# A change to a kernel

A Trainium2 kernel in raw Bass. Each change is traced through the code before it is run; then its result is given, and at the end why.

## The kernel

This version passes the check below. Parts that the changes do not touch are left out, as marked.

~~~python
from contextlib import ExitStack
import numpy as np
import concourse.bass as bass
from concourse import mybir
ALU = mybir.AluOpType
ACT = mybir.ActivationFunctionType
F32 = mybir.dt.float32
BF16 = mybir.dt.bfloat16
AX_X = mybir.AxisListType.X
P = 128
BANK = 512
LN_EPS = 1e-5
DA_EPS = float(np.float32(1e-6))
DELTA_HI = 1e18
INV_GUARD = 1e-18
Y_CAP = 1e18
def adaln_mamba_moe(nc, x, W_val, W_gate, taps, W_BC, W_deltaT, delta_base, W_tau, A_log, W_out, gate_W, W1, b1, W2, b2,
                    route_scale, cT, wmod, ident, onehot, earlier, out):
    NB, L, D = x.shape
    G = D // P
    N = A_log.shape[1]
    T = BANK
    TPB = T // P
    TB = 2 * T
    NQ = NB * L // T
    NK = NQ // 2
    NU = NK * G
    NC = NU * N
    QPB = L // T
    E = gate_W.shape[1]
    EX = E + 1
    HID = W1.shape[3]
    HT = HID // P
    MODS = wmod.shape[1] // D
    M_SA, M_CA, M_GA, M_SB, M_CB, M_GB = range(6)
    WIN = 2 * N
    BROW = 64
    AW = 3 * G
    GROUPS = ((0, 1, 2), (3, 4, 5), (6, 7, 8))
    x_flat = x.rearrange("b l d -> (b l) d")
    out_flat = out.rearrange("b l d -> (b l) d")
    def dram(name, shape, dt=F32):
        return nc.dram_tensor(name, shape, dt).ap()
# ... lines 44 to 56 left out
    with ExitStack() as ctx:
        ctx.enter_context(nc.allow_non_contiguous_dma(reason="tables and slices of blocks"))
        def sb(name, shape, dt=F32):
            return ctx.enter_context(nc.sbuf_tensor(name, shape, dt))
        def sem(name):
            return ctx.enter_context(nc.semaphore(name))
        def ge(eng, s, value):
            if value > 0:
                eng.wait_ge(s, value)
        ps = ctx.enter_context(nc.psum_tensor("ps", [P, 8, BANK], F32))
        JOB_BANK, JOB_BANKS, X_BANK = 0, 4, 4
# ... lines 68 to 90 left out
        gy = sb("gy", [P, TB])
# ... lines 92 to 122 left out
        def flat(ap):
            return ap.rearrange("p a b -> p (a b)")
        gT = bct[0:EX, :]
# ... lines 126 to 138 left out
        def col(b, m, g):
            return modc[:, m * G + g, b:b + 1]
# ... lines 141 to 144 left out
        wval = flat(uu[:])
        halo = gy[:, 0:G * 2 * NQ].rearrange("p (g i) -> p g i", g=G)
        hx = hs[:, 0, 0:D]
        mrow = w2r[:].rearrange("p e h d -> p (e h) d")
# ... lines 149 to 156 left out
        NH = 2 * NQ
# ... lines 158 to 167 left out
        LOADS = 10
        with nc.Block() as block:
# ... lines 170 to 204 left out
            def _(act):
                act.wait_ge(ld_c, 32)
                nc.scalar.activation(csilu, cs, ACT.Silu).then_inc(silu_done, 1)
                for g in range(G):
                    ins = nc.scalar.activation(absA[:, :, g], alog[:, g, :], ACT.Exp)
                ins.then_inc(a_done, 1)
                act.wait_ge(halo_c, 1)
                act.wait_ge(halo_v, 2)
                nc.scalar.activation(hspread[:, 0:1], hmom[:, 1:2], ACT.Sqrt, bias=consts[0:NH, 0:1]).then_inc(halo_sq, 1)
                act.wait_ge(wdt_mm, 1)
                for i in range(G):
                    nc.scalar.activation(wdt[:, i, :], ps[:, i, :], ACT.Identity).then_inc(wdt_ev, 1)
# ... lines 217 to 257 left out
            def _(dve):
                v = nc.vector
                count = [0]
                def done(ins):
                    count[0] += 1
                    ins.then_inc(setup_v, 1)
# ... lines 264 to 273 left out
                dve.wait_ge(mod_mm, 1)
                for m, add in enumerate((0.0, 1.0, 0.0, 0.0, 1.0, 0.0)):
                    done(v.tensor_scalar(mrow[0:NB, m, :], ps[0:NB, m, :], add, None, ALU.add))
                dve.wait_ge(setup_v, 6)
                for i, m in enumerate((M_GA, M_GB)):
# ... lines 279 to 281 left out
                for i in range(2):
                    done(v.tensor_scalar(signs[0:NB, i, :], signs[0:NB, i, :], -1.0, None, ALU.add))
                    done(v.tensor_scalar(mags[0:NB, i, :], mags[0:NB, i, :], 0.25, None, ALU.max))
                dve.wait_ge(setup_v, 14)
                v.tensor_tensor(mrow[0:NB, M_GB, :], signs[0:NB, 1, :], mags[0:NB, 1, :], ALU.mult).then_inc(rows_v, 1)
# ... lines 287 to 289 left out
                dve.wait_ge(a_done, 1)
                done(v.tensor_scalar(negA[:], absA, -1.0, None, ALU.mult))
                done(v.tensor_scalar(halfA[:], absA, 0.5, None, ALU.mult))
                done(v.tensor_scalar(inv_kappa[:], absA, 1.0 / DA_EPS, None, ALU.mult))
                done(v.reciprocal(coef[:], absA))
                dve.wait_ge(setup_v, count[0])
# ... lines 296 to 299 left out
                dve.wait_ge(setup_v, count[0])
                done(v.tensor_scalar(delta_lo[:], delta_lo[:], 1.0 / Y_CAP, None, ALU.mult))
                dve.wait_ge(mod_t, 1)
                done(v.tensor_copy(flat(modc[:]), ps[:, 7, 0:MODS * G * NB]))
                dve.wait_ge(setup_v, count[0])
                dve.wait_ge(halo_mm, 1)
                n = 4
                for step_, (m, op) in enumerate(((M_CA, ALU.mult), (M_SA, ALU.add))):
                    if step_:
                        dve.wait_ge(halo_v, n)
# ... lines 310 to 331 left out
        B_ld = [sem("B_loaded_0"), sem("B_loaded_1")]
        us_ld, nr_ln, nr_exp, nr_product, nr_minus, nrd_done = (
            sem("u_loaded"), sem("nrd_ln"), sem("nrd_exp"), sem("nrd_product"), sem("nrd_minus"), sem("nrd_done"))
        gate_ld, gy_st = sem("gate_loaded"), sem("gated_y_stored")
# ... lines 336 to 359 left out
        w2_ld = [sem(f"w2_loaded_{i}") for i in range(3)]
        mm_out, mm_t2, mm_log, mm_gT, mm_w1, mm_w2 = (
            sem("mm_out"), sem("mm_t2"), sem("mm_log"), sem("mm_gT"), sem("mm_w1"), sem("mm_w2"))
        ev_out, ev_t2, ev_log, ev_gT, ev_w1, ev_w2 = (
            sem("ev_out"), sem("ev_t2"), sem("ev_log"), sem("ev_gT"), sem("ev_w1"), sem("ev_w2"))
        f_dga, f_stat, f_sqrt, f_rstd, f_xn, f_top, f_gates, gelu_done, gated_hid = (
            sem("f_diagonal"), sem("f_stats"), sem("f_sqrt"), sem("f_rstd"), sem("f_normalized"), sem("f_top_steps"),
            sem("f_gates"), sem("gelu_done"), sem("gated_hidden"))
        NF = 6
        NS = len(stage)
        fold_ld, fold_st = [sem(f"fold_loaded_{i}") for i in range(NS)], [sem(f"fold_stored_{i}") for i in range(NS)]
        fold_rows, fold_done, fold_b2, fold_b2st = sem("fold_rows"), sem("fold_done"), sem("fold_b2"), sem("fold_b2_stored")
        def fold_src(i):
            b, j = divmod(i, NF)
            if j == 0:
                return W_out, woutg_d[b], G
            lo, hi = 2 * (j - 1), min(2 * j, EX)
            return (W2[lo:hi].rearrange("e p h d -> p e h d"), w2g_d[b, lo:hi].rearrange("e p h d -> p e h d"), HT * (hi - lo))
        def has(q):
            return 0 <= q < NQ
        def aw_consumed(i):
            q, j = divmod(i, AW)
            return (mm_gate, mm_val, mm_p)[j // G], G * q + j % G + 1
        def carries(c):
            u = unit(c)
            kept = L // TB - 1
            whole, part = divmod(u // G, L // TB)
            return whole * kept * G * N + part * G * N + c % (G * N) + 1
        def adds(c):
            return (N - 1) * (c // N) + c % N
        def unit(c):
            return c // N
        def hid_free(q, e):
            return 12 * q + (0, 0, 0, 0, 4, 4, 4, 8, 8)[e]
        WINDOWS = range(-3, NQ + 3)
        def sync_slot(sp, H, r):
            c = WIN * H + r
            qa, qn, qf, qp = H + 2, H + 3, H - 2, H - 3
            def load_aw(q, j):
                if not has(q):
# ... lines 400 to 411 left out
            def load_w1(q, e):
                q, e = q + e // EX, e % EX
                if not has(q):
                    return
                i = EX * q + e
                ge(sp, mm_w1, 2 * (i - 1))
                sp.dma_start(w1r[:, i % 2], W1[e]).then_inc(w1_ld[i % 2], 16)
            def load_w2(q, grp):
                if not has(q):
                    return
                ge(sp, mm_w2, 12 * q + 4 * grp)
                if grp == 0:
                    sp.wait_ge(mm_out, 4 * (q + 1))
                for e in GROUPS[grp]:
                    sp.dma_start(w2r[:, e % 3], w2g_d[q // QPB, e]).then_inc(w2_ld[e % 3], 16)
            def load_gate_row(q, e):
                if not has(q):
                    return
                if e < 2:
                    sp.wait_ge(g_st, 16 * (q + 1))
                ge(sp, gated_hid, 8 * q + e - 1)
                sp.dma_start(gbc[:, e % 2, :], g_d[q, e, :].partition_broadcast(P)).then_inc(gb_ld[e % 2], 16)
            def store_half(dst, q, g0, g1, src):
                return sp.dma_start(dst[q // 2, g0:g1, :, (q % 2) * T:(q % 2 + 1) * T].rearrange("g p t -> p g t"), src)
# ... lines 436 to 441 left out
            def load_unit(u):
                k, g = divmod(u, G)
                if g == 0:
                    sp.wait_ge(st_delta, 64 * (k + 1))
                ge(sp, abar_done, N * (u - 1))
                sp.dma_start(delta[:, u % 2, :], delta_d[k, g]).then_inc(u_ld[u % 2], 16)
            if r in (1, 17) and 0 <= c // N + 1 < NU and (c // N + 1) % G:
                load_unit(c // N + 1)
            if r == 21 and H % 2 and 0 <= (H + 1) // 2 < NK:
                load_unit(G * ((H + 1) // 2))
            if r in (14, 30) and 0 <= c // N + 1 < NU:
                u = c // N + 1
                if u % G == 0:
                    sp.wait_ge(st_u, 32 * (u // G + 1))
                ge(sp, uB_done, N * u)
                sp.dma_start(us[:], u_d[u // G, u % G]).then_inc(us_ld, 16)
            if r == 24 and H % 2 and 0 <= (H + 1) // 2 < NK:
                k = (H + 1) // 2
                sp.wait_ge(st_b, 16 * (2 * k + 2))
                ge(sp, B_ready, G * N * (k - 1))
                lo = BROW * (k % 2)
                sp.dma_start(Brow[lo:lo + 3 * N, :], b_d[k].rearrange("j n t -> (j n) t")).then_inc(B_ld[k % 2], 16)
            if r in (3, 19) and 0 <= c // N - 1 < NU:
                u = c // N - 1
                sp.wait_ge(y_gated, u + 1)
                sp.dma_start(gy_d[u // G, u % G], gy[:]).then_inc(gy_st, 16)
            if r in (10, 26) and 0 <= c // N < NU:
                u = c // N
                ge(sp, gy_st, 16 * u)
                if u + 1 < NU:
                    sp.wait_ge(nr_minus, u + 2)
                    sp.wait_ge(nrd_done, u + 2)
                if u % G == 0:
                    sp.wait_ge(st_gate, 16 * (2 * (u // G) + 2))
                sp.dma_start(gy[:], gate_d[u // G, u % G]).then_inc(gate_ld, 16)
            if r == 0:
                load_aw(qa, 10)
# ... lines 479 to 489 left out
            if r == 5:
                if has(qa):
                    sp.wait_ge(silu_g, qa + 1)
                    store_half(gate_d, qa, 0, G, xa[:]).then_inc(st_gate, 16)
                    store_half(u_d, qa, 0, G, uu[:]).then_inc(st_u, 16)
                if has(qp):
                    sp.wait_ge(ev_w2, 12 * (qp + 1))
                    sp.dma_start(out_flat[qp * T:(qp + 1) * T, :].rearrange("(t p) d -> p t d", p=P), x1[:]).then_inc(out_st, 16)
                if has(qf):
                    k, half = divmod(qf, 2)
# ... lines 500 to 502 left out
                    sp.dma_start(gyin, gy_d[k, :, :, half * T:(half + 1) * T].rearrange("g p t -> p g t")).then_inc(gy_ld, 16)
                    ge(sp, mm_w2, 12 * qf)
                    sp.dma_start(wout, woutg_d[qf // QPB]).then_inc(wo_ld, 16)
                    if qf % QPB == 0:
                        sp.dma_start(b2g[:], b2g_d[qf // QPB]).then_inc(b2_ld, 16)
            if r == 6:
                load_aw(qn, 0)
                load_aw(qn, 1)
            if r == 6 and has(qf):
                ge(sp, out_st, 16 * qf)
                sp.dma_start(x1[:], x_flat[qf * T:(qf + 1) * T, :].rearrange("(t p) d -> p t d", p=P)).then_inc(x1_ld, 16)
            if r == 11 and has(qn):
                ge(sp, a_log1p, 2 * qn - 1)
                sp.dma_start(xa[:], x_flat[qn * T:(qn + 1) * T, :].rearrange("(t p) d -> p t d", p=P)).then_inc(ax_ld, 16)
            if r == 9:
                load_w2(qf, 0)
            if r == 10 and has(qa):
                sp.wait_ge(ev_bc, qa + 1)
                half = slice((qa % 2) * T, (qa % 2 + 1) * T)
                sp.dma_start(c_d[qa // 2, :, half], bct[N:2 * N, :]).then_inc(st_c, 16)
            if r == 11 and has(qa):
                sp.wait_ge(b_split, 5 * (qa + 1))
                half = slice((qa % 2) * T, (qa % 2 + 1) * T)
# ... lines 526 to 536 left out
            if r == 15:
                load_w1(qf, 4)
            if r == 16 and has(qf):
                sp.wait_ge(ev_gT, qf + 1)
                sp.dma_start(g_d[qf], gT).then_inc(g_st, 16)
            if r == 17:
                load_gate_row(qf, 0)
                load_gate_row(qf, 1)
                load_w1(qf, 5)
            if r in (18, 19, 20):
                load_gate_row(qf, r - 16)
            if r == 20 and has(qa):
                sp.wait_ge(delta_done, 2 * qa + 2)
                store_half(delta_d, qa, 2, 4, rel).then_inc(st_delta, 16)
# ... lines 551 to 580 left out
            if 0 <= f < 2 * NF * NB + 4:
                if f % 2 == 0 and f // 2 < NF * NB:
                    i = f // 2
                    if i % NF == 0:
# ... lines 585 to 593 left out
                i = (f - 3) // 2
                if f % 2 and 0 <= i < NF * NB:
                    _, dst, w = fold_src(i)
                    sp.wait_ge(fold_done, i + 1)
# ... lines 598 to 602 left out
        def act_window(act, H, w):
            s = nc.scalar
            qa, qn, qf, qp = H + 2, H + 3, H - 2, H - 3
            c0 = WIN * H + 4 * w + 4
            states = [c for c in range(c0, c0 + 4) if 0 <= c < NC]
            def square(c):
                u = unit(c)
                if c % N == 0:
                    act.wait_ge(nrd_done, u + 1)
                ge(act, pw_done, c - 5)
                s.activation(inv[:, c % 6, :], nrd[:, u % 2, :], ACT.Square, bias=1.0,
                             scale=kappa[:, c % N, u % G:u % G + 1]).then_inc(sq_done, 1)
            def log(c):
                act.wait_ge(sq_done, c + 1)
                s.activation(inv[:, c % 6, :], inv[:, c % 6, :], ACT.Ln, bias=consts[:, 1:2]).then_inc(ln_done, 1)
            def exps(c):
                u = unit(c)
                act.wait_ge(ln_done, c + 1)
                s.activation(inv[:, c % 6, :], inv[:, c % 6, :], ACT.Exp, scale=-1.0).then_inc(inv_done, 1)
                ge(act, thinv_done, c - 2)
                s.activation(th[:, c % 3, :], delta[:, u % 2, :], ACT.Tanh,
                             scale=halfA[:, c % N, u % G:u % G + 1]).then_inc(th_done, 1)
                ge(act, scan_done, c - 3)
                s.activation(abar[:, c % 4, :], delta[:, u % 2, :], ACT.Exp,
                             scale=negA[:, c % N, u % G:u % G + 1]).then_inc(abar_done, 1)
            def take_t(q, gs):
                if has(q):
                    ge(act, st_delta, 32 * q)
                    for g in gs:
                        act.wait_ge(mm_t, G * q + g + 1)
                        s.activation(hTv[:, g, :], ps[:, bank_of["t", q, g], :], ACT.Identity,
                                     bias=col(q // QPB, M_SA, g), scale=col(q // QPB, M_CA, g)).then_inc(ev_t, 1)
            def take_gate(q, ms):
                if has(q):
                    for m in ms:
                        act.wait_ge(mm_gate, G * q + m + 1)
                        s.activation(xa[:, m, :], ps[:, bank_of["gate", q, m], :], ACT.Identity).then_inc(ev_gate, 1)
            def take_val(q, m):
                if has(q):
                    ge(act, st_u, 16 * q)
                    act.wait_ge(mm_val, G * q + m + 1)
                    s.activation(uu[:, m, :], ps[:, bank_of["val", q, m], :], ACT.Identity,
                                 scale=tapc[:, 1, m:m + 1]).then_inc(ev_val, 1)
            def silus(q):
                if has(q):
                    act.wait_ge(conv_edges, q + 1)
                    s.activation(uu[:], uu[:], ACT.Silu).then_inc(silu_u, 1)
                    act.wait_ge(ev_gate, G * (q + 1))
                    s.activation(xa[:], xa[:], ACT.Silu).then_inc(silu_g, 1)
            def take_p(q, gp):
                if has(q):
                    if gp == 0:
                        act.wait_ge(st_h, 16 * (q + 1))
                    else:
                        act.wait_ge(st_delta, 32 * q + 16)
                    for i in range(2):
                        g = 2 * gp + i
                        act.wait_ge(mm_p, G * q + g + 1)
                        o = ps[:, bank_of["p", q, g], :]
                        s.activation(rel[:, i, :], o, ACT.Relu, bias=tau_bias[:, g:g + 1])
                        s.activation(lnw[:, i, :], o, ACT.Abs, bias=tau_bias[:, g:g + 1]).then_inc(ev_p, 1)
            def softplus_exp(q, gp):
                if has(q):
                    act.wait_ge(ev_p, G * q + 2 * gp + 2)
                    s.activation(lnw, lnw, ACT.Exp, scale=-1.0).then_inc(a_exp, 1)
            def softplus_ln(q, gp):
                if has(q):
                    act.wait_ge(a_corr, 2 * q + gp + 1)
                    s.activation(lnw, lnw, ACT.Ln, bias=1.0).then_inc(a_ln, 1)
            def take_t2(q, gs):
                if has(q):
                    for g in gs:
                        act.wait_ge(mm_t2, G * q + g + 1)
                        s.activation(hf[:, g, :], ps[:, bank_of["t2", q, g], :], ACT.Identity,
                                     bias=col(q // QPB, M_SB, g), scale=col(q // QPB, M_CB, g)).then_inc(ev_t2, 1)
            def take_w1(q, e):
                if has(q):
                    ge(act, mm_w2, hid_free(q, e))
                    for h in range(HT):
                        act.wait_ge(mm_w1, HT * (EX * q + e) + h + 1)
                        s.activation(hid[:, e % 4, h, :], ps[:, bank_of["w1", q, HT * e + h], :], ACT.Identity,
                                     bias=b1_sb[:, e * HT + h:e * HT + h + 1]).then_inc(ev_w1, 1)
            def gelu(q, grp):
                if has(q):
                    act.wait_ge(ev_w1, HT * (EX * q + GROUPS[grp][-1] + 1))
                    for e in GROUPS[grp]:
                        s.activation(hid[:, e % 4], hid[:, e % 4], ACT.Gelu).then_inc(gelu_done, 1)
            def inverse_delta(u, place):
                if 0 <= u < NU:
                    if place == "logs":
                        act.wait_ge(u_ld[u % 2], 16 * (u // 2 + 1))
                        ge(act, scan_done, N * (u - 1))
                        s.activation(nrd[:, u % 2, :], delta[:, u % 2, :], ACT.Ln).then_inc(nr_ln, 1)
                    else:
                        act.wait_ge(nr_ln, u + 1)
                        s.activation(nrd[:, u % 2, :], nrd[:, u % 2, :], ACT.Exp, scale=-1.0).then_inc(nr_exp, 1)
            def at(place):
                if w % 4 == 1 and place in ("logs", 0):
                    inverse_delta((WIN * H + 4 * w) // N + 1, place)
                if w == 0:
                    if place == "start":
                        take_w1(qp, 8)
                        gelu(qp, 2)
                    if place == "squared":
                        take_val(qa, 2)
                    if place == 0:
                        take_val(qa, 3)
                if w == 1:
                    if place == "start":
                        silus(qa)
                    if place == 0:
                        take_p(qa, 0)
                    if place == 1:
                        softplus_exp(qa, 0)
                if w == 2:
                    if place == "logs":
                        softplus_ln(qa, 0)
                        if has(qf):
                            act.wait_ge(f_stat, (TPB + 1) * (qf + 1))
                            s.activation(rstdF[:, :, 0], momF[:, :, 1], ACT.Sqrt, bias=consts[:, 0:1]).then_inc(f_sqrt, 1)
                    if place == 3:
                        take_t2(qf, (0, 1))
                if w == 3:
                    if place == "half squared":
                        take_t2(qf, (2, 3))
                    if place == "half logs":
                        take_p(qa, 1)
                    if place == "logs" and has(qf):
                        act.wait_ge(mm_log, qf + 1)
                        s.activation(flat(sco[:]), ps[:, bank_of["log", qf, 0], 0:TPB * E], ACT.Sigmoid).then_inc(ev_log, 1)
                    if place == 0:
                        softplus_exp(qa, 1)
                    if place == 1:
                        take_w1(qf, 0)
                    if place == 3:
                        take_w1(qf, 1)
                if w == 4:
                    if place == "start":
                        take_w1(qf, 2)
                        gelu(qf, 0)
                    if place == "logs":
                        softplus_ln(qa, 1)
                    if place == 1:
                        take_w1(qf, 3)
                if w == 5:
                    if place == "start" and has(qn):
                        act.wait_ge(a_stat, (TPB + 1) * (qn + 1))
                        s.activation(rstdA[:, :, 0], momA[:, :, 1], ACT.Sqrt, bias=consts[:, 0:1]).then_inc(a_sqrt, 1)
                    if place == 0:
                        take_w1(qf, 4)
                    if place == 2:
                        take_w1(qf, 5)
                    if place == 3:
                        take_t(qn, (0, 1))
                if w == 6:
                    if place == "start":
                        take_t(qn, (2, 3))
                        gelu(qf, 1)
                    if place == "squared":
                        take_gate(qn, (0, 1))
                    if place == 0:
                        take_gate(qn, (2, 3))
                    if place == 2:
                        take_val(qn, 0)
                if w == 7:
                    if place == "start":
                        take_val(qn, 1)
                    if place == 0:
                        take_w1(qf, 6)
                    if place == 2:
                        take_w1(qf, 7)
            at("start")
            for c in states[0:2]:
                square(c)
            at("half squared")
            for c in states[2:4]:
                square(c)
            at("squared")
            for c in states[0:2]:
                log(c)
            at("half logs")
            for c in states[2:4]:
                log(c)
            at("logs")
            for i in range(4):
                if states:
                    exps(states[i])
                at(i)
        def pe_jobs(H, r):
            qa, qn, qf, qp = H + 2, H + 3, H - 2, H - 3
            table = {
                0: [("val", qa, 2)], 1: [("val", qa, 3)],
                3: [("w2", qp, 8), ("w2", qp, 9)], 4: [("w2", qp, 10), ("w2", qp, 11)],
                5: [("p", qa, 0), ("p", qa, 1)],
                7: [("out", qf, 0), ("out", qf, 1)], 8: [("out", qf, 2), ("out", qf, 3)],
                9: [("bc", qa, 0)],
                11: [("t2", qf, g) for g in range(G)],
                12: [("p", qa, 2), ("p", qa, 3), ("log", qf, 0)],
                13: [("w1", qf, 0), ("w1", qf, 1)], 14: [("w1", qf, 2), ("w1", qf, 3)],
                15: [("w1", qf, 4), ("w1", qf, 5), ("gT", qf, 0)],
                17: [("w1", qf, 6), ("w1", qf, 7)],
                20: [("w2", qf, 0), ("w2", qf, 1)], 21: [("w2", qf, 2), ("w2", qf, 3), ("w1", qf, 8), ("w1", qf, 9)],
                22: [("w1", qf, 10), ("w1", qf, 11)],
                23: [("t", qn, g) for g in range(G)],
                24: [("gate", qn, 0), ("gate", qn, 1)], 25: [("gate", qn, 2), ("gate", qn, 3)],
                26: [("val", qn, 0)], 27: [("val", qn, 1)],
                28: [("w2", qf, 4), ("w2", qf, 5)], 29: [("w2", qf, 6), ("w2", qf, 7), ("w1", qf, 12), ("w1", qf, 13)],
                30: [("w1", qf, 14), ("w1", qf, 15)], 31: [("w1", qf, 16), ("w1", qf, 17)],
            }
            return [j for j in table.get(r, []) if has(j[1])]
        bank_of, before = {}, {}
        order = [j for H in WINDOWS for r in range(WIN) for j in pe_jobs(H, r)]
        for i, j in enumerate(order):
            bank_of[j] = JOB_BANK + i % JOB_BANKS
            before[j] = order[i - JOB_BANKS] if i >= JOB_BANKS else None
        def taken(j):
            kind, q, i = j
            if kind == "t":
                return ev_t, G * q + i + 1
            if kind == "gate":
                return ev_gate, G * q + i + 1
            if kind == "val":
                return conv_done, G * q + i + 1
            if kind == "p":
                return ev_p, G * q + i + 1
            if kind == "bc":
                return b_split, 5 * (q + 1)
            if kind == "out":
                return ev_out, TPB * q + i + 1
            if kind == "t2":
                return ev_t2, G * q + i + 1
            if kind == "log":
                return ev_log, q + 1
            if kind == "gT":
                return ev_gT, q + 1
            if kind == "w1":
                return ev_w1, HT * EX * q + i + 1
            return ev_w2, 12 * q + i + 1
        def pe_slot(pe, H, r):
            t = nc.tensor
            c = WIN * H + r
            def weights(i):
                pe.wait_ge(aw_ld[i % 4], 16 * (i // 4 + 1))
                return aw[:, i % 4, :].rearrange("p (k m) -> p k m", k=G)
            def job(j):
                kind, q, i = j
                o = ps[:, bank_of[j], :]
                if before[j] is not None:
                    sm, value = taken(before[j])
                    pe.wait_ge(sm, value)
# ... lines 853 to 857 left out
                elif kind == "gate":
# ... lines 859 to 862 left out
                    mm.then_inc(mm_gate, 1)
                elif kind == "val":
                    pe.wait_ge(ev_t, G * (q + 1))
                    w = weights(AW * q + G + i)
# ... lines 867 to 880 left out
                elif kind == "out":
# ... lines 882 to 889 left out
                    for k in range(G):
                        mm = t.matmul(o[:, k * P:(k + 1) * P], hf[:, k, i * P:(i + 1) * P], dga[:, k, :], start=False,
                                      stop=(k == G - 1), skip_group_check=True)
                    mm.then_inc(mm_out, 1)
                elif kind == "t2":
                    pe.wait_ge(f_xn, q + 1)
# ... lines 896 to 898 left out
                elif kind == "log":
# ... lines 900 to 904 left out
                    mm.then_inc(mm_log, 1)
                elif kind == "gT":
                    pe.wait_ge(f_gates, q + 1)
                    for tt in range(TPB):
                        mm = t.transpose(o[0:EX, tt * P:(tt + 1) * P], gates[:, tt, :], identity[:])
                    mm.then_inc(mm_gT, 1)
                elif kind == "w1":
                    e, h = divmod(i, HT)
                    n = EX * q + e
# ... lines 914 to 918 left out
                    mm.then_inc(mm_w1, 1)
                elif kind == "w2":
                    grp, tt = divmod(i, TPB)
                    if tt == 0:
# ... lines 923 to 929 left out
                    if grp == 2:
                        t.matmul(o, gT[:, tt * P:(tt + 1) * P], b2g[:], start=True, stop=False)
                    for e in GROUPS[grp]:
                        for h in range(HT):
                            mm = t.matmul(o, hid[:, e % 4, h, tt * P:(tt + 1) * P], w2r[:, e % 3, h, :],
                                          start=(grp < 2 and e % 3 == 0 and h == 0), stop=(e % 3 == 2 and h == HT - 1))
                    mm.then_inc(mm_w2, 1)
            if 0 <= c + 1 < NC:
                k, n, u = (c + 1) // (G * N), (c + 1) % N, unit(c + 1)
# ... lines 939 to 948 left out
        def dve_slot(dve, H, r):
            v = nc.vector
            c = WIN * H + r
            qa, qn, qf, qp = H + 2, H + 3, H - 2, H - 3
            def X(c):
                return flat(ps[:, X_BANK + 2 * (c % 2):X_BANK + 2 * (c % 2) + 2, :])
            def times_u(c):
                if 0 <= c < NC:
                    u = unit(c)
                    dve.wait_ge(B_ready, c + 1)
                    dve.wait_ge(us_ld, 16 * (u + 1))
                    v.tensor_tensor(X(c), X(c), us[:], ALU.mult).then_inc(uB_done, 1)
            def times_abar(c):
                if 0 <= c < NC:
                    dve.wait_ge(abar_done, c + 1)
                    dve.wait_ge(uB_done, c + 1)
                    v.scalar_tensor_tensor(X(c), abar[:, c % 4, :], 1.0, X(c), ALU.add, ALU.mult).then_inc(p1_done, 1)
            def times_weight(c):
                if 0 <= c < NC:
                    u = unit(c)
                    dve.wait_ge(thinv_done, c + 1)
                    dve.wait_ge(p1_done, c + 1)
                    v.scalar_tensor_tensor(X(c), X(c), coef[:, c % N, u % G:u % G + 1], inv[:, c % 6, :], ALU.mult,
                                           ALU.mult).then_inc(pw_done, 1)
            def times_ratio(c):
                if 0 <= c < NC:
                    u = unit(c)
                    dve.wait_ge(pw_done, c + 1)
                    v.scalar_tensor_tensor(X(c), nrd[:, u % 2, :], inv_kappa[:, c % N, u % G:u % G + 1], X(c), ALU.add,
                                           ALU.mult).then_inc(bu_done, 1)
            def scan(c):
                if 0 <= c < NC:
                    u = unit(c)
                    dve.wait_ge(bu_done, c + 1)
                    if c >= 2:
                        dve.wait_ge(y_added, adds(c - 1 if (c - 2) % N == 0 else c - 2))
                    first = (u // G) % (L // TB) == 0
                    v.tensor_tensor_scan(hs[:, c % 2, :], abar[:, c % 4, :], X(c),
                                         0.0 if first else carry[:, u % G, c % N:c % N + 1], ALU.mult, ALU.add).then_inc(scan_done, 1)
            def stats_of(src, st, mom, sm, base_):
                for tt in range(TPB):
                    v.bn_stats(st[:, tt, :], src[:, tt, :]).then_inc(sm, 1)
                dve.wait_ge(sm, base_ + TPB)
                for tt in range(TPB):
                    ins = v.bn_aggr(mom[:, tt, :], st[:, tt, :])
                ins.then_inc(sm, 1)
            def rstd_of(rstd, mom, sm, i):
                v.reciprocal(rstd[:, :, 0], rstd[:, :, 0]).then_inc(sm, 1)
                dve.wait_ge(sm, 2 * i + 1)
                v.scalar_tensor_tensor(rstd[:, :, 1], mom[:, :, 0], -1.0, rstd[:, :, 0], ALU.mult, ALU.mult).then_inc(sm, 1)
            def gate_y(u):
                if 0 <= u < NU:
                    dve.wait_ge(y_added, (N - 1) * (u + 1))
                    dve.wait_ge(gate_ld, 16 * (u + 1))
                    v.tensor_tensor(gy[:], ysum[:], gy[:], ALU.mult).then_inc(y_gated, 1)
            def add_x1(kind, q, i, done, taken_):
                if has(q):
                    dve.wait_ge(done, i + 1)
                    j = i - (4 if kind == "out" else 12) * q
                    v.tensor_tensor(x1[:, j % TPB, :], ps[:, bank_of[kind, q, j], :], x1[:, j % TPB, :], ALU.add).then_inc(taken_, 1)
            def rounded(q, gp):
                if has(q):
                    dve.wait_ge(a_exp, 2 * q + gp + 1)
                    ge(dve, a_log1p, 2 * q + gp)
                    if gp == 0:
                        dve.wait_ge(st_gate, 16 * (q + 1))
                    elif has(qf):
                        dve.wait_ge(f_gates, qf + 1)
                    v.tensor_scalar(tt1[gp], lnw, 1.0, -1.0, ALU.add, ALU.add).then_inc(a_t, 1)
            def convolve(q, m):
                if has(q):
                    i = G * q + m + 1
                    o = ps[:, bank_of["val", q, m], :]
                    dve.wait_ge(ev_val, i)
                    v.scalar_tensor_tensor(uu[:, m, 1:T], o[:, 0:T - 1], tapc[:, 0, m:m + 1], uu[:, m, 1:T], ALU.mult,
                                           ALU.add).then_inc(tap_left, 1)
                    dve.wait_ge(tap_left, i)
                    v.scalar_tensor_tensor(uu[:, m, 0:T - 1], o[:, 1:T], tapc[:, 2, m:m + 1], uu[:, m, 0:T - 1], ALU.mult,
                                           ALU.add).then_inc(conv_done, 1)
                    if m == G - 1:
                        dve.wait_ge(conv_done, i)
                        v.tensor_tensor(uu[:, :, 0:1], uu[:, :, 0:1], vhalo[:, :, q:q + 1], ALU.add)
                        v.tensor_tensor(uu[:, :, T - 1:T], uu[:, :, T - 1:T], vhalo[:, :, NQ + q:NQ + q + 1],
                                        ALU.add).then_inc(conv_edges, 1)
            def split_b(q):
                if has(q):
                    o = ps[0:N, bank_of["bc", q, 0], :]
                    n = [5 * q]
                    def step(ins):
                        n[0] += 1
                        ins.then_inc(b_split, 1)
                        dve.wait_ge(b_split, n[0])
# ... lines 1041 to 1046 left out
            def top_two(q):
                n = [0]
                def step(ins):
                    n[0] += 1
                    ins.then_inc(f_top, 1)
                    dve.wait_ge(f_top, q * 8 + n[0])
                dve.wait_ge(ev_log, q + 1)
                ge(dve, mm_gT, q)
                step(v.tensor_scalar(sco[:], sco[:], rs_sb[:, 0:1], None, ALU.mult))
                other = sco[:].unsqueeze(2).broadcast_to([P, TPB, E, E])
                mine = sco[:].unsqueeze(3).broadcast_to([P, TPB, E, E])
                v.tensor_tensor(above, other, mine, ALU.is_gt)
                step(v.tensor_tensor(ties, other, mine, ALU.is_equal))
                step(v.tensor_tensor(ties, ties, low[:].unsqueeze(1).broadcast_to([P, TPB, E, E]), ALU.mult))
                step(v.tensor_tensor(above, above, ties, ALU.add))
                step(v.tensor_reduce(rank[:], above, AX_X, ALU.add))
                step(v.scalar_tensor_tensor(gates[:, :, 0:E], rank[:], 1.5, sco[:], ALU.is_lt, ALU.mult))
                step(v.tensor_reduce(gsum[:], gates[:, :, 0:E], AX_X, ALU.add))
                step(v.reciprocal(gsum[:], gsum[:]))
                assert n[0] == 8
                v.tensor_tensor(gates[:, :, 0:E], gates[:, :, 0:E], gsum[:].unsqueeze(2).broadcast_to([P, TPB, E]),
                                ALU.mult).then_inc(f_gates, 1)
            def early():
                if r in (1, 17):
                    gate_y(c // N - 1)
                if r == 5 and has(qf) and qf % QPB == 0:
                    ge(dve, mm_out, TPB * qf)
                    for g in range(G):
                        ins = v.tensor_scalar(dga[:, g, :], identity[:], col(qf // QPB, M_GA, g), None, ALU.mult)
                    ins.then_inc(f_dga, 1)
                if r == 7:
                    rounded(qa, 0)
                if r == 15:
                    rounded(qa, 1)
                if r == 10 and has(qf):
                    dve.wait_ge(f_sqrt, qf + 1)
                    rstd_of(rstdF, momF, f_rstd, qf)
                if r == 20 and has(qn):
                    dve.wait_ge(a_sqrt, qn + 1)
                    rstd_of(rstdA, momA, a_rstd, qn)
                if r in (27, 28):
                    convolve(qn, r - 27)
                if r in (1, 2):
                    convolve(qa, r + 1)
            def late():
                if r in (3, 4):
                    for i in (0, 1):
                        add_x1("w2", qp, 12 * qp + 8 + 2 * (r - 3) + i, mm_w2, ev_w2)
                if r in (7, 8):
                    if r == 7 and has(qf):
                        dve.wait_ge(x1_ld, 16 * (qf + 1))
                    for i in (0, 1):
                        add_x1("out", qf, 4 * qf + 2 * (r - 7) + i, mm_out, ev_out)
                if r == 9:
                    if has(qf):
                        dve.wait_ge(ev_out, TPB * (qf + 1))
                        stats_of(x1, statsF, momF, f_stat, qf * (TPB + 1))
                    if has(qa):
                        dve.wait_ge(mm_bc, qa + 1)
                        ge(dve, st_c, 16 * qa)
                        ge(dve, mm_w2, 12 * qf)
                        ge(dve, g_st, 16 * qf)
                        v.tensor_copy(bct[:], ps[0:2 * N, bank_of["bc", qa, 0], :]).then_inc(ev_bc, 1)
                if r == 10:
                    split_b(qa)
                if r == 14 and has(qf):
                    top_two(qf)
                if r == 15 and has(qf):
                    dve.wait_ge(mm_gT, qf + 1)
                    ge(dve, st_c, 16 * min(qa + 1, NQ))
                    v.tensor_copy(gT, ps[0:EX, bank_of["gT", qf, 0], :]).then_inc(ev_gT, 1)
                if r == 18 and has(qn):
                    dve.wait_ge(ax_ld, 16 * (qn + 1))
                    stats_of(xa, statsA, momA, a_stat, qn * (TPB + 1))
                if r in (20, 21):
                    for i in (0, 1):
                        add_x1("w2", qf, 12 * qf + 2 * (r - 20) + i, mm_w2, ev_w2)
                if r in (28, 29):
                    for i in (0, 1):
                        add_x1("w2", qf, 12 * qf + 4 + 2 * (r - 28) + i, mm_w2, ev_w2)
            times_weight(c)
            early()
            times_ratio(c)
            times_u(c + 1)
            scan(c)
            times_abar(c + 1)
            late()
        def pool_slot(pool, H, r):
            gp_ = nc.gpsimd
            c = WIN * H + r
            qa, qn, qf, qp = H + 2, H + 3, H - 2, H - 3
            def times_C(c):
                if 0 <= c < NC:
                    u = unit(c)
                    pool.wait_ge(scan_done, c + 1)
                    pool.wait_ge(C_ld[c % 2], 16 * (c // 2 + 1))
                    if (u // G) % (L // TB) + 1 < L // TB:
                        gp_.tensor_copy(carry[:, u % G, c % N:c % N + 1], hs[:, c % 2, TB - 1:TB]).then_inc(carry_done, 1)
                        pool.wait_ge(carry_done, carries(c))
                    gp_.tensor_tensor(hs[:, c % 2, :], hs[:, c % 2, :], Cb[:, c % 2, :], ALU.mult).then_inc(hC_done, 1)
                    if c % N:
                        pool.wait_ge(hC_done, c + 1)
                        if c % N == 1:
                            ge(pool, y_gated, u)
                        else:
                            pool.wait_ge(y_added, adds(c - 1))
                        gp_.tensor_tensor(ysum[:], hs[:, 1 - c % 2, :] if c % N == 1 else ysum[:], hs[:, c % 2, :],
                                          ALU.add).then_inc(y_added, 1)
            def weight(c):
                if 0 <= c < NC:
                    u = unit(c)
                    pool.wait_ge(inv_done, c + 1)
                    pool.wait_ge(th_done, c + 1)
                    gp_.tensor_tensor(inv[:, c % 6, :], inv[:, c % 6, :], th[:, c % 3, :], ALU.mult).then_inc(thinv_done, 1)
            def normalize(dst, src, rstd, done):
                for tt in range(TPB):
                    ins = gp_.tensor_scalar(dst[:, tt, :], src[:, tt, :], rstd[:, tt, 0:1], rstd[:, tt, 1:2], ALU.mult, ALU.add)
                ins.then_inc(done, 1)
            def gating(q, e):
                if has(q):
                    pool.wait_ge(gelu_done, EX * q + e + 1)
                    pool.wait_ge(gb_ld[e % 2], 16 * (4 * q + e // 2 + 1))
                    gp_.tensor_tensor(hid[:, e % 4], hid[:, e % 4], gbc[:, e % 2, :].unsqueeze(1).broadcast_to([P, HT, T]),
                                      ALU.mult).then_inc(gated_hid, 1)
            def correction(q, gp):
                if has(q):
                    pool.wait_ge(a_t, 2 * q + gp + 1)
                    gp_.tensor_tensor(tt1[gp], tt1[gp], lnw, ALU.subtract).then_inc(a_corr, 1)
            def log1p(q, gp):
                if has(q):
                    pool.wait_ge(a_ln, 2 * q + gp + 1)
                    gp_.tensor_tensor(lnw, lnw, tt1[gp], ALU.subtract).then_inc(a_log1p, 1)
            def softplus(q, gp):
                if has(q):
                    pool.wait_ge(a_log1p, 2 * q + gp + 1)
                    gp_.tensor_tensor(rel, rel, lnw, ALU.add).then_inc(a_sum, 1)
                    pool.wait_ge(a_sum, 2 * q + gp + 1)
                    for i in range(2):
                        g = 2 * gp + i
                        ins = gp_.tensor_scalar(rel[:, i, :], rel[:, i, :], delta_lo[:, g:g + 1], DELTA_HI, ALU.max, ALU.min)
                    ins.then_inc(delta_done, 1)
            def newton(u, place):
                if 0 <= u < NU:
                    if place == 7:
                        pool.wait_ge(nr_exp, u + 1)
                        ge(pool, gy_st, 16 * (u - 1))
                        gp_.tensor_tensor(gy[:], delta[:, u % 2, :], nrd[:, u % 2, :], ALU.mult).then_inc(nr_product, 1)
                    if place == 8:
                        pool.wait_ge(nr_product, u + 1)
                        gp_.tensor_scalar(gy[:], gy[:], -2.0, None, ALU.add).then_inc(nr_minus, 1)
                    if place == 9:
                        pool.wait_ge(nr_minus, u + 1)
                        gp_.tensor_tensor(nrd[:, u % 2, :], nrd[:, u % 2, :], gy[:], ALU.mult).then_inc(nrd_done, 1)
            times_C(c - 1)
            weight(c + 2)
            if r % N in (7, 8, 9):
                newton(c // N + 1, r % N)
            if r == 1:
                gating(qp, 6)
            if r == 2:
                gating(qp, 7)
            if r == 8:
                correction(qa, 0)
            if r == 10:
                log1p(qa, 0)
                if has(qf):
                    pool.wait_ge(f_rstd, 2 * qf + 2)
                    normalize(xn, x1, rstdF, f_xn)
            if r == 11:
                softplus(qa, 0)
            if r == 16:
                correction(qa, 1)
            if r in (17, 18, 19):
                gating(qf, r - 17)
            if r == 18:
                log1p(qa, 1)
            if r == 19:
                softplus(qa, 1)
            if r == 21 and has(qn):
                pool.wait_ge(a_rstd, 2 * qn + 2)
                normalize(xa, xa, rstdA, a_xn)
            if r in (25, 26, 27):
                gating(qf, r - 22)
            f = c + 6
            if 0 <= f < 2 * NF * NB:
                i, part = divmod(f, 2)
                _, _, w = fold_src(i)
                lo, hi = 2 * part, min(2 * part + 2, w)
                if part == 0:
                    pool.wait_ge(fold_ld[i % NS], 16 * (i // NS + 1))
                    if i % NF == 0:
                        pool.wait_ge(fold_rows, 32 * (i // NF + 1))
                        ge(pool, fold_b2st, 16 * (i // NF))
                        gp_.tensor_tensor(fold_b2g, b2g[:], gbc[0:EX, 1, :], ALU.mult).then_inc(fold_b2, 1)
                if lo < hi:
                    row = gbc[:, 0 if i % NF == 0 else 1, :].unsqueeze(1).broadcast_to([P, hi - lo, T])
                    ins = gp_.tensor_tensor(stage[i % NS][:, lo:hi, :], stage[i % NS][:, lo:hi, :], row, ALU.mult)
                    if hi == w:
                        ins.then_inc(fold_done, 1)
        with nc.Block() as block:
            @block.sync
            def _(sp):
                for H in WINDOWS:
                    for r in range(WIN):
                        sync_slot(sp, H, r)
                sp.wait_ge(out_st, 16 * NQ)
            @block.scalar
            def _(act):
                for H in WINDOWS:
                    for w in range(WIN // 4):
                        act_window(act, H, w)
            @block.tensor
            def _(pe):
                for H in WINDOWS:
                    for r in range(WIN):
                        pe_slot(pe, H, r)
            @block.vector
            def _(dve):
                for H in WINDOWS:
                    for r in range(WIN):
                        dve_slot(dve, H, r)
            @block.gpsimd
            def _(pool):
                for H in WINDOWS:
                    for r in range(WIN):
                        pool_slot(pool, H, r)
def kernel(**inputs):
# ... lines 1274 to 1278 left out
    NB, L, D = a["L0_attn_x"].shape
    E, _, H = a["L0_ffn_W1"].shape
    G = D // 128
# ... lines 1282 to 1284 left out
    gate4 = W_in[:, D:].reshape(G, 128, G, 128)
    W1 = _np.concatenate([a["L0_ffn_W1"], a["L0_ffn_Ws1"][None]], axis=0)
    W2 = _np.concatenate([a["L0_ffn_W2"], a["L0_ffn_Ws2"][None]], axis=0)
    laid = {
        "x": a["L0_attn_x"],
# ... lines 1290 to 1301 left out
        "W2": W2.reshape(E + 1, H // 128, 128, D).transpose(0, 2, 1, 3),
        "b2": _np.concatenate([a["L0_ffn_b2"], a["L0_ffn_bs2"][None, :]], axis=0),
        "route_scale": a["L0_ffn_route_scale"].reshape(1),
        "cT": a["L0_c"].T,
        "wmod": a["L0_wmod"],
        "ident": _np.eye(128, dtype=_np.float32),
        "onehot": _np.tile(_np.eye(a["L0_attn_A_log"].shape[1], dtype=_np.float32), (3, 1)).astype(
# ... lines 1309 to 1313 left out
    for name, arr in laid.items():
        arr = c(arr)
        arrays[f"in_{name}"] = arr
        args.append(nc.dram_tensor(f"in_{name}", arr.shape, _mybir.dt.from_np(arr.dtype), kind="ExternalInput").ap())
    args.append(nc.dram_tensor("out_0", a["L0_attn_x"].shape, _mybir.dt.float32, kind="ExternalOutput").ap())
# ... lines 1319 to 1322 left out
~~~

## The check

Each version is built for the chip and then run in the instruction-level simulator with its race detector on. The run must end, and the outputs must be finite and agree with the reference within bounds. A version can fail by a data race, a semaphore race, a deadlock, NaN or inf, wrong values, a read of memory that it has not written, or a refusal by the build. The simulator fills memory that was never written with NaN and refuses most reads of bytes that still belong to an earlier tile.

## Change 1, to the kernel above

~~~diff
--- before.py
+++ after.py
@@ -717,6 +717,7 @@
                 if w == 2:
                     if place == "logs":
                         softplus_ln(qa, 0)
+                    if place == 0:
                         if has(qf):
                             act.wait_ge(f_stat, (TPB + 1) * (qf + 1))
                             s.activation(rstdF[:, :, 0], momF[:, :, 1], ACT.Sqrt, bias=consts[:, 0:1]).then_inc(f_sqrt, 1)
@@ -792,21 +793,21 @@
             qa, qn, qf, qp = H + 2, H + 3, H - 2, H - 3
             table = {
                 0: [("val", qa, 2)], 1: [("val", qa, 3)],
-                3: [("w2", qp, 8), ("w2", qp, 9)], 4: [("w2", qp, 10), ("w2", qp, 11)],
+                2: [("w2", qp, 8), ("w2", qp, 9)], 3: [("w2", qp, 10), ("w2", qp, 11)],
                 5: [("p", qa, 0), ("p", qa, 1)],
                 7: [("out", qf, 0), ("out", qf, 1)], 8: [("out", qf, 2), ("out", qf, 3)],
                 9: [("bc", qa, 0)],
                 11: [("t2", qf, g) for g in range(G)],
                 12: [("p", qa, 2), ("p", qa, 3), ("log", qf, 0)],
                 13: [("w1", qf, 0), ("w1", qf, 1)], 14: [("w1", qf, 2), ("w1", qf, 3)],
-                15: [("w1", qf, 4), ("w1", qf, 5), ("gT", qf, 0)],
+                15: [("w1", qf, 4), ("w1", qf, 5)], 16: [("gT", qf, 0)],
                 17: [("w1", qf, 6), ("w1", qf, 7)],
-                20: [("w2", qf, 0), ("w2", qf, 1)], 21: [("w2", qf, 2), ("w2", qf, 3), ("w1", qf, 8), ("w1", qf, 9)],
-                22: [("w1", qf, 10), ("w1", qf, 11)],
-                23: [("t", qn, g) for g in range(G)],
+                20: [("w2", qf, 0), ("w2", qf, 1)], 21: [("w2", qf, 2), ("w2", qf, 3)],
+                22: [("w1", qf, 8), ("w1", qf, 9)],
+                23: [("t", qn, g) for g in range(G)] + [("w1", qf, 10), ("w1", qf, 11)],
                 24: [("gate", qn, 0), ("gate", qn, 1)], 25: [("gate", qn, 2), ("gate", qn, 3)],
-                26: [("val", qn, 0)], 27: [("val", qn, 1)],
-                28: [("w2", qf, 4), ("w2", qf, 5)], 29: [("w2", qf, 6), ("w2", qf, 7), ("w1", qf, 12), ("w1", qf, 13)],
+                26: [("val", qn, 0), ("w1", qf, 12)], 27: [("val", qn, 1), ("w1", qf, 13)],
+                28: [("w2", qf, 4), ("w2", qf, 5)], 29: [("w2", qf, 6), ("w2", qf, 7)],
                 30: [("w1", qf, 14), ("w1", qf, 15)], 31: [("w1", qf, 16), ("w1", qf, 17)],
             }
             return [j for j in table.get(r, []) if has(j[1])]
@@ -1078,7 +1079,7 @@
                     rounded(qa, 0)
                 if r == 15:
                     rounded(qa, 1)
-                if r == 10 and has(qf):
+                if r == 11 and has(qf):
                     dve.wait_ge(f_sqrt, qf + 1)
                     rstd_of(rstdF, momF, f_rstd, qf)
                 if r == 20 and has(qn):
@@ -1092,11 +1093,11 @@
                 if r in (3, 4):
                     for i in (0, 1):
                         add_x1("w2", qp, 12 * qp + 8 + 2 * (r - 3) + i, mm_w2, ev_w2)
-                if r in (7, 8):
-                    if r == 7 and has(qf):
+                if r in (8, 9):
+                    if r == 8 and has(qf):
                         dve.wait_ge(x1_ld, 16 * (qf + 1))
                     for i in (0, 1):
-                        add_x1("out", qf, 4 * qf + 2 * (r - 7) + i, mm_out, ev_out)
+                        add_x1("out", qf, 4 * qf + 2 * (r - 8) + i, mm_out, ev_out)
                 if r == 9:
                     if has(qf):
                         dve.wait_ge(ev_out, TPB * (qf + 1))
@@ -1118,12 +1119,12 @@
                 if r == 18 and has(qn):
                     dve.wait_ge(ax_ld, 16 * (qn + 1))
                     stats_of(xa, statsA, momA, a_stat, qn * (TPB + 1))
-                if r in (20, 21):
+                if r in (21, 22):
                     for i in (0, 1):
-                        add_x1("w2", qf, 12 * qf + 2 * (r - 20) + i, mm_w2, ev_w2)
-                if r in (28, 29):
+                        add_x1("w2", qf, 12 * qf + 2 * (r - 21) + i, mm_w2, ev_w2)
+                if r in (29, 30):
                     for i in (0, 1):
-                        add_x1("w2", qf, 12 * qf + 4 + 2 * (r - 28) + i, mm_w2, ev_w2)
+                        add_x1("w2", qf, 12 * qf + 4 + 2 * (r - 29) + i, mm_w2, ev_w2)
             times_weight(c)
             early()
             times_ratio(c)
@@ -1193,7 +1194,7 @@
                         gp_.tensor_tensor(gy[:], delta[:, u % 2, :], nrd[:, u % 2, :], ALU.mult).then_inc(nr_product, 1)
                     if place == 8:
                         pool.wait_ge(nr_product, u + 1)
-                        gp_.tensor_scalar(gy[:], gy[:], -2.0, None, ALU.add).then_inc(nr_minus, 1)
+                        gp_.tensor_scalar(gy[:], gy[:], 1.0, -2.0, ALU.mult, ALU.add).then_inc(nr_minus, 1)
                     if place == 9:
                         pool.wait_ge(nr_minus, u + 1)
                         gp_.tensor_tensor(nrd[:, u % 2, :], nrd[:, u % 2, :], gy[:], ALU.mult).then_inc(nrd_done, 1)
@@ -1201,9 +1202,9 @@
             weight(c + 2)
             if r % N in (7, 8, 9):
                 newton(c // N + 1, r % N)
+            if r == 0:
+                gating(qp, 6)
             if r == 1:
-                gating(qp, 6)
-            if r == 2:
                 gating(qp, 7)
             if r == 8:
                 correction(qa, 0)
~~~

### Trace

1. The hunks, in the diff's order.
- ACT `w == 2`: the F-side Sqrt (`rstdF`, wait on `f_stat`, increment of `f_sqrt`) moves from place "logs" to place 0.
- `pe_jobs`: w2 8..11 go to r 2 and 3; gT gets r 16; w1 8,9 go to r 22; w1 10,11 go to r 23 **after** the four t jobs; w1 12 and 13 go to r 26 and 27, each after a val job. `bank_of` and `before` are computed from this order.
- DVE: `rstd_of(rstdF…)` r 10→11; the out adds 7,8→8,9; the w2 adds 20,21→21,22 and 28,29→29,30.
- Pool: the Newton "minus" gets a multiply by 1.0; `gating(qp, 6)` and `gating(qp, 7)` move to r 0 and 1.

2. Constants. The table's job counts give G = 4, HT = 2, EX = 9; `WIN = 2 * N` with r up to 31 gives N = 16. NQ is not printed as a number. `JOB_BANKS` is 4, and `before[j] = order[i - JOB_BANKS]`, so each job waits for the evacuation of the job four earlier in the list.

3. Does the moved Sqrt close a cycle? Take H = 2, qf = 0, with c counted inside the window. ACT reaches place 0 of w 2 after `exps(12)`, which needs `thinv_done` 10 (Pool slot 7) and `scan_done` 9 (DVE r 8). `square(15)` needs `pw_done` 10 (DVE r 9). `f_stat` comes from late r 9, so it can be met. DVE r 11 then waits for `f_sqrt`; its own `times_weight(11)` needs `thinv_done` 12, from Pool slot 9. Pool slot 10 waits for `f_rstd` 2·qf+2 only after `weight(12)`, so DVE r 11 is not held by it. The reciprocal and the following op keep their wait on `sm`. No cycle here.

4. Out adds at r 8 and 9. At r 9 the adds precede `dve.wait_ge(ev_out, TPB * (qf + 1))` on the same queue, so all four increments are issued first and the statistics wait for their completion. Numbering the list of a full window from 0: val 2,3 = 0,1; w2 8..11 = 2..5; p 0,1 = 6,7; out = 8..11; bc = 12. The bc job waits for out 0 (index 8), added at r 8, and DVE asks for `mm_bc` only at late r 9. Closed.

5. w2 8 at r 2 waits for the job four earlier, which is index 55 of the previous full window, w1 16. ACT evacuates that in `take_w1(qp, 8)` at w 0 "start". Gating 6 at Pool r 0 waits for `gelu_done`, from the `gelu(qp, 2)` of the same place. ACT gets there after `exps` of state 35 of the previous window, needing `scan_done` 32 (DVE r 31) and `thinv_done` 33 (Pool slot 30); neither needs Pool slot 0. The loads of gate rows 6 and 7 lie in lines left out, so nothing is claimed of them.

6. gT at r 16. Indices: t2 = 13..16, p 2,3 = 17,18, log = 19, w1 0..5 = 20..25, gT = 26. Its predecessor is index 22, w1 2, evacuated by `take_w1(qf, 1)` at w 3 place 3, after `exps(19)`, which needs `scan_done` 16, that is scan(15). DVE issues scan(15) at r 15 before `late()`, where it waits for `mm_gT`. Tight, but on the printed lines it is satisfied.

7. The second half, continuing: w1 6,7 = 27,28; w2 0..3 = 29..32; w1 8,9 = 33,34; t 0..3 = 35..38; w1 10,11 = 39,40; gate 0..3 = 41..44. w1 8 waits for w2 0 (index 29), added at r 21: available to `take_w1(qf, 4)` at w 5 place 0.

8. Can w1 10 start? Its predecessor is index 39−4 = 35, t 0 of qn, because exactly four t jobs stand before it in r 23. `taken` gives `return ev_t, G * q + i + 1`, so PE waits for `ev_t` ≥ 4·qn+1. For H = 2, qn = 5, that is 21. The only increments of `ev_t` are in `take_t`.

9. Where does ACT run `take_t(qn, (0, 1))`? In w 5, `if place == 3`. The same window has, one place earlier, `if place == 2: take_w1(qf, 5)`. That runs `act.wait_ge(mm_w1, HT * (EX * q + e) + h + 1)` with e = 5, h = 0: value 2·5+1 = 11 at qf = 0. The eleventh increment of `mm_w1` is from w1 10 itself, since w1 0..9 give ten.

10. So PE, at w1 10, waits for `ev_t` 21, which ACT issues only after place 2; ACT, at place 2, waits for `mm_w1` 11, which PE issues only after w1 10. Both programs run these waits in program order: `for i in range(4)` in `act_window` fixes places 0,1,2,3, and `for H … for r` fixes the PE order. Could the PE's reorder window help? The Trainium skill's TensorE page lets LDWEIGHTS pass in-flight matmuls but keeps MATMULs in program order, and the explicit wait precedes w1 10's matmul anyway. No other engine increments `ev_t` or `mm_w1` in the printed lines. In the former order w1 10 stood before t 0, so the wait pointed the other way.

11. When are both present? qf = H−2 ≥ 0 and qn = H+3 < NQ give H = 2 as the first, provided NQ ≥ 6. In windows without qn, w1 10 follows w1 9 and waits for w2 2 (r 22), harmless; in windows without qf there is no w1. The carry between blocks of TB, used when `L // TB` exceeds 1, and the `NB` batches with `NQ = NB * L // T` point to NQ of 8 or more: two batches of 2048 rows give 8. With NQ of 4 the cycle would not appear; this is the remaining doubt.

12. The remaining places. w1 12 (46) waits for gate 1 (42), taken at w 6 "squared"; ACT wants it at w 7 place 0, later. w1 13 (48) waits for gate 3 (44), at w 6 place 0. w2 4..7 (49..52) wait for val 0 (`conv_done`, r 27), w1 12, val 1 (r 28) and w1 13: DVE adds them at r 29 and 30, behind both convolutions. Newton: in-place `gy·1.0 − 2` is the same value, legal on GpSimd in SBUF, under the same `nr_product` wait.

13. Forecast: the t jobs inserted ahead of w1 10 make PE and ACT wait on each other in the first window where qf and qn both exist, on every schedule. Nothing earlier in the printed lines fails, so the run would stop in a deadlock.

Verdict before the run: it deadlocks (chance of passing: 4 in 100).

### Result

The version deadlocked.

~~~text
DeadlockException: Deadlock detected!
simulate(): machine quiescent with 10 timeline(s) still parked — deadlock:
  Core 0: PE waits for ACT, ACT waits for PE.
  Core 0: PE is stuck at I-11814 (EventSemaphore, just before kernel.py:919): ev_t (Sem171) is 20 and must be >= 21. ACT I-4730 (Activation, kernel.py:633) would add 1, but comes 6 instructions after I-4719, where ACT is stuck; 43 more instructions would add to it.
  Core 0: ACT is stuck at I-4719 (Activation, kernel.py:683): mm_w1 (Sem209) is 10 and must be >= 11. PE I-11818 (Matmult, kernel.py:919) would add 1, but comes 4 instructions after I-11814, where PE is stuck; 277 more instructions would add to it.
  Core 0: SP is stuck at I-904 (DMACopy, kernel.py:418): mm_w1 (Sem209) is 10 and must be >= 12. PE I-11818 (Matmult, kernel.py:919) would add 1, but comes 4 instructions after I-11814, where PE is stuck; 277 more instructions would add to it.
  Core 0: PL is stuck at I-29405 (EventSemaphore, just before kernel.py:1147): scan_done (Sem149) is 88 and must be >= 89. DVE I-20528 (TensorScalarPtr, kernel.py:987) would add 1, but comes 3 instructions after I-20524, where DVE is stuck; 423 more instructions 
~~~

## Trying a fix

Steps 8 to 10 found it: PE waits for `ev_t` 21 (now 20) at line 919; ACT, stuck on `mm_w1` 11 (now 10) at line 683, would supply it. SP's 12 is downstream; the text is cut. Entry 23 must issue w1 10 and 11 before the t jobs.

~~~diff
--- before.py
+++ after.py
@@ -805,5 +805,5 @@
                 20: [("w2", qf, 0), ("w2", qf, 1)], 21: [("w2", qf, 2), ("w2", qf, 3)],
                 22: [("w1", qf, 8), ("w1", qf, 9)],
-                23: [("t", qn, g) for g in range(G)] + [("w1", qf, 10), ("w1", qf, 11)],
+                23: [("w1", qf, 10), ("w1", qf, 11)] + [("t", qn, g) for g in range(G)],
                 24: [("gate", qn, 0), ("gate", qn, 1)], 25: [("gate", qn, 2), ("gate", qn, 3)],
                 26: [("val", qn, 0), ("w1", qf, 12)], 27: [("val", qn, 1), ("w1", qf, 13)],
~~~

w1 10 and 11 now wait for w2 2 and 3, added by DVE at r 22. t 0 to 3 wait for w1 8 to 11, which ACT takes before `take_t`. Gates now follow the t jobs by four places and keep their indices 41..44, so the predecessors of the jobs behind them stay as traced. The remaining risk is the early gating at Pool r 0 and 1 and the early w1 12, whose loads are partly left out; likely their slots suffice. Chance of passing: 88 in 100.

The patched version passed the check.

The run confirms that the cycle is gone and that no second fault lay behind it for these inputs; the patched version was not run on a chip. The patch cures the fault by job order and adds no wait. It gives up only the placing of the t jobs ahead of w1 10 and 11, which keep r 23. The try's "must issue w1 10 and 11 before the t jobs" is stricter than the rule: with only t 0 and t 1 ahead of them, w1 10 and 11 would wait for w1 8 and 9, which ACT takes at place 0, before it waits for w1 10; that order was not run. The forecast's "likely their slots suffice" was a guess at left-out lines. The other hunks passed together; none was tested alone.

## Why change 1 failed

The deciding rule is in the code: `before[j] = order[i - JOB_BANKS]` makes a PE job wait for the evacuation of the job four places earlier, so a table order also fixes waits on ACT. Before the change w1 10 and 11 stood ahead of the t jobs, which waited for w1 8..11, taken earlier by ACT. A chip would hang too: the Trainium skill's page on debugging hangs lists an unsatisfiable set of semaphore waits (not run).

The trace in hindsight. The trace's forecast was right, and steps 8 to 10 decided it. Step 11 rested on a guess about NQ, which is not printed. The failing message settles it: 1 + 43 increments of `ev_t` remain after 20, so 64 = 4·16; 1 + 277 of `mm_w1` remain after 10, so 288 = 18·16. NQ is 16, and the cycle first appears at H = 2 as said. Step 5 left the gate-row loads open, since they lie in lines left out; the patched version passed with both gatings at their new slots. It also keeps the moves cleared in steps 3, 4, 6 and 12.

To carry over. When jobs are reordered in a table that assigns PSUM banks in rotation, recompute each job's predecessor and compare that predecessor's evacuation, by its place in the evacuating engine's program, with that engine's waits for the job itself and for the jobs behind it in the PE's order.
